# A change to a kernel

A Trainium2 kernel in raw Bass. Each change is traced through the code before it is run; then its result is given, and at the end why.

## The kernel

This version passes the check below. Parts that the changes do not touch are left out, as marked.

~~~python
from contextlib import ExitStack
import concourse.bass as bass
from concourse import mybir
ALU = mybir.AluOpType
ACT = mybir.ActivationFunctionType
AX = mybir.AxisListType
F32 = mybir.dt.float32
BF16 = mybir.dt.bfloat16
F16 = mybir.dt.float16
F8 = mybir.dt.float8e4
I32 = mybir.dt.int32
U32 = mybir.dt.uint32
U8 = mybir.dt.uint8
RMAX = bass.bass_isa.ReduceOp.max
ds = bass.ds
P = 128
F8_ONE = 56
EPS = 1e-5
SHIFT = 64.0
# ... lines 20 to 25 stand in the diff
        self.eng, self.sem, self.base, self.n = eng, sem, base, 0
    def then(self, ins):
        ins.then_inc(self.sem, 1)
        self.n += 1
    def wait(self):
        self.eng.wait_ge(self.sem, self.base + self.n)
def over(ap, shape, axis):
    return ap.unsqueeze(axis).to_broadcast(shape)
def build(nc, x, adj_t, g0_w, g0_b, g0_a, gate_w, gate_b, w1, w2, w3, g1_wt, g1_b,
          router_wt, router_b, f_w1, f_b1, f_w2, f_b2, out):
    N, D = x.shape
    NB = N // P
    E0, _, H0 = w1.shape
    E1 = router_wt.shape[1]
    H1 = f_w1.shape[1] // E1
    HC0 = H0 // P
    TOP = 2
    TILES = N * TOP // P + E0
    ROWS = TILES * P
    EH1 = E1 * H1
    KC1 = EH1 // P
# ... lines 47 to 54 stand in the diff
        def ps(name, shape, dt, ctx=whole):
            return ctx.enter_context(nc.psum_tensor(name, shape, dt))
        def sem(name):
            return whole.enter_context(nc.semaphore(name))
        equal_one = sb("equal_one", [P, NB, N], U8)
# ... lines 60 to 73 stand in the diff
            v.then(dve.reciprocal(t, root))
            v.wait()
            v.then(dve.tensor_tensor(t, t, var, ALU.mult))
            v.wait()
            v.then(dve.tensor_tensor(t, t, root, ALU.add))
            v.wait()
            v.then(dve.reciprocal(r, t))
            v.wait()
            v.then(dve.tensor_scalar(r, r, 2.0, None, ALU.mult))
        def row_norms(dve, v, var_ready, root_ready, arrived=None):
            Q = NB // 4
            for q in range(4):
                if arrived:
                    dve.wait_ge(arrived[q], 16)
                with dve.Fori(0, Q) as c:
                    dve.bn_stats(stats[:, ds(c + q * Q, 1), :], xs[:, ds(c + q * Q, 1), :]).then_inc(v.sem, 1)
            v.n += NB
            v.wait()
# ... lines 92 to 94 left out
            v.wait()
            v.then(dve.tensor_scalar(mean[:, :], mean[:, :], 0.5, None, ALU.mult))
            v.then(dve.tensor_tensor(tmp[2][:, :], tmp[2][:, :], tmp[2][:, :], ALU.mult))
            v.wait()
            v.then(dve.scalar_tensor_tensor(out=tmp[3][:, :], in0=tmp[2][:, :], scalar=D / 4.0, in1=tmp[3][:, :],
                                            op0=ALU.mult, op1=ALU.add))
            v.wait()
            dve.tensor_scalar(tmp[0][:, :], tmp[3][:, :], 1.0 / D, EPS, ALU.mult, ALU.add).then_inc(var_ready, 1)
            dve.wait_ge(root_ready, 1)
            inverse_root(dve, v, rstd[:, :], tmp[0][:, :], tmp[1][:, :], tmp[2][:, :])
            v.wait()
        attend_ctx = ExitStack()
        parts = sb("parts", [P, NB, V3], BF16, attend_ctx)
        with ExitStack() as ctx:
            G = 4
# ... lines 110 to 116 stand in the diff
            ha = sb("ha", [P, G, D], F32, ctx)
            values = sb("values", [P, NB, PART], F32, ctx)
            score = sb("score", [P, NB], F32, ctx)
            hsum = sb("hsum", [P, NB], F32, ctx)
            top = sb("top", [P, 2], F32, ctx)
            ps_t = ps("ps_t", [P, 2, G * P], F32, ctx)
            ps_v = ps("ps_v", [P, 2, G * D], F32, ctx)
            x_in = [sem(f"x_in{i}") for i in range(4)]
            w_in, zeroed, cleared = sem("w_in"), sem("zeroed"), sem("cleared")
            ids_ready, ids_zero = sem("ids_ready"), sem("ids_zero")
            v_a, var_ready, root_ready = sem("v_a"), sem("var_ready"), sem("root_ready")
            xn_ready, xt_ready, xt_copied = sem("xn_ready"), sem("xt_ready"), sem("xt_copied")
            val_ready, val_copied, hb_ready, h_ready = sem("val_ready"), sem("val_copied"), sem("hb_ready"), sem("h_ready")
            h_free = sem("h_free")
            local_top, all_top, weight_ready, high_ready, mid_ready = sem("local_top"), sem("all_top"), sem("weight_ready"), sem("high_ready"), sem("mid_ready")
            bias_ready = sem("bias_ready")
            with nc.Block() as block:
                @block.sync
                def _(sp):
                    q = NB // 4
                    for i in range(4):
                        sp.dma_start(xs[:, i * q:(i + 1) * q, :],
                                     x[i * q * P:(i + 1) * q * P, :].rearrange("(c p) d -> p c d", p=P)).then_inc(x_in[i], 16)
# ... lines 140 to 153 stand in the diff
                @block.scalar
                def _(act):
                    act.dma_start(w_sb[:, :], g0_w).then_inc(w_in, 16)
                    act.dma_start(b_bc[:, :], g0_b.partition_broadcast(P)).then_inc(w_in, 16)
# ... lines 158 to 164 stand in the diff
                        for k in range(2):
                            g = i * 2 + k
                            act.wait_ge(xt_ready, g + 1)
                            act.activation(xnt[:, k, :], ps_t[:, k, :], ACT.Copy).then_inc(xt_copied, 1)
                            act.wait_ge(val_ready, g + 1)
                            act.activation(values[:, ds(g * G, G), 0:D],
                                           ps_v[:, k, :].rearrange("p (c d) -> p c d", c=G), ACT.Copy).then_inc(val_copied, 1)
                            act.wait_ge(hb_ready, g + 1)
                            act.activation(h[:, k, :, :], h[:, k, :, :], ACT.Tanh).then_inc(h_ready, 1)
                    act.wait_ge(bias_ready, 1)
                    act.activation(values[:, :, D], score[:, :], ACT.Exp, bias=top[:, 0:1]).then_inc(weight_ready, 1)
                    act.wait_ge(high_ready, 1)
                    act.activation(parts[:, :, 0:PART], values[:, :, :], ACT.Copy).then_inc(high_ready, 1)
                    act.wait_ge(mid_ready, 1)
                    act.activation(parts[:, :, PART:2 * PART], values[:, :, :], ACT.Copy).then_inc(mid_ready, 1)
                    act.wait_ge(cleared, 16)
# ... lines 181 to 187 stand in the diff
                            pe.wait_ge(xn_ready, g + 1)
                            for c in range(G):
                                t = pe.transpose(ps_t[:, k, c * P:(c + 1) * P], xn[:, k, c, :], ident[:, :])
                            t.then_inc(xt_ready, 1)
                            pe.wait_ge(xt_copied, g + 1)
                            for c in range(G):
                                m = pe.matmul(ps_v[:, k, c * D:(c + 1) * D], xnt[:, k, c * P:(c + 1) * P], w_sb[:, :],
                                              start=True, stop=True)
                            m.then_inc(val_ready, 1)
                @block.vector
                def _(dve):
                    v = Steps(dve, v_a)
                    dve.memset(zeros[:, :], 0.0).then_inc(zeroed, 1)
                    row_norms(dve, v, var_ready, root_ready, x_in)
                    base = v.n
                    dve.wait_ge(w_in, 48)
                    STEPS = 1
                    with dve.Fori(0, NB // G // 2) as i:
                        for k in range(2):
# ... lines 207 to 213 left out
                            dve.tensor_tensor(h[:, k, :, :], values[:, ds(g * G, G), 0:D],
                                              over(b_bc[:, :], [P, G, D], 1), ALU.add).then_inc(hb_ready, 1)
                            dve.wait_ge(h_ready, g + 1)
# ... lines 217 to 219 left out
                            dve.wait_ge(v_a, g * STEPS + (base + 1))
                            dve.tensor_reduce(score[:, ds(g * G, G)], ha[:, :, :], AX.X, ALU.add).then_inc(h_free, 1)
# ... lines 222 to 225 left out
                    dve.tensor_scalar(top[:, 0:1], top[:, 1:2], -1.0, SHIFT, ALU.mult, ALU.add).then_inc(bias_ready, 1)
                    dve.wait_ge(weight_ready, 1)
                    v.then(dve.tensor_scalar(hsum[:, :], hsum[:, :], 0.0, None, ALU.not_equal))
                    v.wait()
                    v.then(dve.tensor_tensor(values[:, :, D], values[:, :, D], hsum[:, :], ALU.mult))
                    v.wait()
                    dve.wait_ge(val_copied, NB // G)
                    dve.tensor_tensor(values[:, :, 0:D], values[:, :, 0:D],
                                      values[:, :, D:PART].to_broadcast([P, NB, D]), ALU.mult).then_inc(high_ready, 1)
# ... lines 235 to 238 left out
        with ExitStack() as ctx:
# ... lines 240 to 248 left out
            UN = 6
            NH = 2 * NB
            with nc.Block() as block:
# ... lines 252 to 256 left out
                def _(sp):
                    for j in range(NST):
                        load(sp, j, j % NST, None)
                    with sp.Fori(0, NH // NST - 1) as i:
                        for s in range(NST):
                            load(sp, i * NST + (s + NST), s, i * NST + (s + 1))
                    for j in range(NH // NST * NST, NH):
                        load(sp, j, j % NST, j - NST + 1)
                @block.tensor
                def _(pe):
                    with pe.Fori(0, NB // 2) as i:
                        for k in range(2):
                            b = i * 2 + k
                            pe.wait_ge(mask_ready, b * 2 + 2)
                            pe.wait_ge(agg_free, b + 1)
                            pe.ldweights(ident16[:, :], tile_position=(0, 0))
                            for c in range(NB):
                                m = pe.matmul(ps_a[:, k, 0:V3], mask[k][:, c * P:(c + 1) * P].bitcast(F8), parts[:, c, :],
                                              start=(c == 0), stop=(c == NB - 1))
                            m.then_inc(agg_ready, 1)
                @block.vector
                def _(dve):
# ... lines 279 to 285 left out
                    def finish(b, k, n):
# ... lines 287 to 294 left out
                        row = xs[:, ds(b, 1), :].rearrange("p a d -> p (a d)")
# ... lines 296 to 314 left out
                def _(pool):
                    pool.wait_ge(agg_ready, NB)
                @block.scalar
                def _(act):
                    act.wait_ge(agg_ready, NB)
        attend_ctx.close()
# ... lines 321 to 326 stand in the diff
            gb = sb("gb", [P, E0], F32, ctx)
            falling = sb("falling", [P, E0], F32, ctx)
            tile_edge = sb("tile_edge", [P, NB], F32, ctx)
            tile_no = sb("tile_no", [1, TILES], F32, ctx)
            logit = sb("logit", [P, NB, E0], F32, ctx)
# ... lines 332 to 337 left out
            best = [sb(f"best{k}", [P, NB], F32, ctx) for k in range(TOP)]
            which = sb("which", [P, NB], F32, ctx)
# ... lines 340 to 345 left out
            texp = sb("texp", [1, TILES], F32, ctx)
            ps_t = ps("ps_t2", [P, 2, G * P], F32, ctx)
            ps_l = ps("ps_l", [P, NB * E0], F32, ctx)
            ps_rank = ps("ps_rank", [P, E0 * NB], F32, ctx)
            ps_count = ps("ps_count", [P, E0 * NB], F32, ctx)
# ... lines 351 to 357 stand in the diff
                    sp.dma_start(gw[:, :], gate_w).then_inc(gate_in, 16)
                    sp.dma_start(gb[:, :], gate_b.partition_broadcast(P)).then_inc(gate_in, 16)
                @block.gpsimd
                def _(pool):
                    exact = dict(allow_small_or_imprecise_dtypes=True)
                    pool.iota(falling[:, :], pattern=[[-1, E0]], base=E0, channel_multiplier=0, **exact).then_inc(iotas, 1)
                    pool.iota(tile_edge[:, :], pattern=[[P, NB]], base=0, channel_multiplier=0, **exact).then_inc(iotas, 1)
                    pool.iota(tile_no[:, :], pattern=[[1, TILES]], base=0, channel_multiplier=0, **exact).then_inc(iotas, 1)
                    pool.memset(keep[:, :, :], 1.0).then_inc(iotas, 1)
# ... lines 367 to 378 stand in the diff
                    act.activation(tmp[1][:, :], tmp[0][:, :], ACT.Sqrt).then_inc(root_ready, 1)
                    with act.Fori(0, NB // G // 2) as i:
                        for k in range(2):
                            act.wait_ge(xt_ready, i * 2 + (k + 1))
                            act.activation(xnt[:, k, :], ps_t[:, k, :], ACT.Copy).then_inc(xt_copied, 1)
                    act.wait_ge(gap_ready, 1)
                    act.activation(gates[:, 1, :], tmp[0][:, :], ACT.Exp).then_inc(ratio_ready, 1)
                @block.tensor
                def _(pe):
                    pe.wait_ge(gate_in, 32)
                    for g in range(NB // G):
                        k = g % 2
                        pe.wait_ge(xn_ready, g + 1)
                        for c in range(G):
                            t = pe.transpose(ps_t[:, k, c * P:(c + 1) * P], xn[:, g * G + c, :], ident[:, :])
                        t.then_inc(xt_ready, 1)
                        pe.wait_ge(xt_copied, g + 1)
                        for c in range(G):
                            b = g * G + c
# ... lines 398 to 403 stand in the diff
                    pe.matmul(ps_count[:, :], ones16[:, :], rhs, start=True, stop=True).then_inc(count_ready, 1)
                @block.vector
                def _(dve):
                    v = Steps(dve, v_c)
                    row_norms(dve, v, var_ready, root_ready)
                    with dve.Fori(0, NB // G) as g:
                        for c in range(G):
                            b = g * G + c
                            n = dve.tensor_scalar(xn[:, ds(b, 1), :].rearrange("p a d -> p (a d)"),
                                                  xs[:, ds(b, 1), :].rearrange("p a d -> p (a d)"),
# ... lines 414 to 420 stand in the diff
                                             over(gb[:, :], S3, 1), ALU.add))
                    v.wait()
                    for k in range(TOP):
                        v.then(dve.tensor_reduce(best[k][:, :], logit[:, :, :], AX.X, ALU.max))
                        v.wait()
                        v.then(dve.tensor_tensor(pick[:, :, :], logit[:, :, :], over(best[k][:, :], S3, 2), ALU.is_ge))
                        v.wait()
                        v.then(dve.tensor_tensor(pick[:, :, :], pick[:, :, :], over(falling[:, :], S3, 1), ALU.mult))
                        v.wait()
                        v.then(dve.tensor_reduce(which[:, :], pick[:, :, :], AX.X, ALU.max))
                        v.wait()
                        v.then(dve.tensor_tensor(hot[k][:, :, :], over(falling[:, :], S3, 1), over(which[:, :], S3, 2), ALU.is_equal))
                        v.wait()
                        if k == 0:
                            v.then(dve.scalar_tensor_tensor(out=logit[:, :, :], in0=hot[0][:, :, :], scalar=TOPK_LOW,
                                                            in1=logit[:, :, :], op0=ALU.mult, op1=ALU.add))
                            v.wait()
                    dve.tensor_tensor(both[:, :, :].rearrange("p e b -> p b e"), hot[0][:, :, :], hot[1][:, :, :], ALU.add)\
                       .then_inc(both_ready, 1)
                    dve.tensor_tensor(tmp[0][:, :], best[1][:, :], best[0][:, :], ALU.subtract).then_inc(gap_ready, 1)
                    dve.wait_ge(ratio_ready, 1)
                    v.then(dve.tensor_scalar(tmp[1][:, :], gates[:, 1, :], 1.0, None, ALU.add))
                    v.wait()
                    v.then(dve.reciprocal(gates[:, 0, :], tmp[1][:, :]))
                    v.wait()
                    v.then(dve.tensor_tensor(gates[:, 1, :], gates[:, 1, :], gates[:, 0, :], ALU.mult))
                    dve.wait_ge(count_ready, 1)
                    v.then(dve.tensor_tensor_scan(upto[:, :, :].rearrange("p e b -> p (e b)"), keep[:, :, :].rearrange("p e b -> p (e b)"),
                                                  ps_count[:, :], 0.0, ALU.mult, ALU.add))
                    v.wait()
                    v.then(dve.tensor_tensor(over_edge[:, :, :], upto[:, :, NB - 1:NB].to_broadcast([P, E0, NB]),
                                             over(tile_edge[:, :], [P, E0, NB], 1), ALU.is_gt))
                    v.wait()
# ... lines 454 to 456 left out
                    v.wait()
                    v.then(dve.tensor_tensor_scan(cum[:, :], ones_e[:, :], ntiles[:, :], 0.0, ALU.mult, ALU.add))
                    v.wait()
                    v.then(dve.tensor_tensor(first_row[:, :], cum[:, :], ntiles[:, :], ALU.subtract))
                    v.wait()
# ... lines 462 to 464 left out
                    v.wait()
                    v.then(dve.tensor_tensor(place[:, :, :], place[:, :, :], over(first_row[:, :], [P, E0, NB], 2), ALU.add))
                    v.wait()
                    for k in range(TOP):
                        v.then(dve.tensor_tensor(pick[:, :, :], hot[k][:, :, :], place[:, :, :].rearrange("p e b -> p b e"), ALU.mult))
# ... lines 470 to 476 stand in the diff
                    v.then(dve.tensor_reduce(texp[:, :], past[:, :, :], AX.X, ALU.add))
# ... lines 478 to 507 stand in the diff
                for s in range(UN):
                    step(s, s, s)
                with eng.Fori(1, TILES // UN) as i:
                    for j in range(UN):
# ... lines 512 to 617 stand in the diff
            with nc.Block() as block:
# ... lines 619 to 631 stand in the diff
                    act.activation(tmp[1][:, :], tmp[0][:, :], ACT.Sqrt).then_inc(root_ready, 1)
                    Q = NB // 4
                    for q in range(4):
                        c = slice(q * Q, (q + 1) * Q)
                        act.wait_ge(xn_ready, (q + 1) * Q)
                        act.activation(parts2[:, c, 0:D], xn[:, c, :], ACT.Copy).then_inc(high_ready, 1)
                @block.vector
# ... lines 639 to 649 stand in the diff
                    v.wait()
                    base = v.n
# ... lines 652 to 661 left out
                    for q in range(4):
                        c = slice(q * Q, (q + 1) * Q)
                        dve.wait_ge(high_ready, q + 1)
                        v.then(dve.tensor_tensor(parts2[:, c, D:2 * D], xn[:, c, :], parts2[:, c, 0:D], ALU.subtract))
        with ExitStack() as ctx:
# ... lines 667 to 686 left out
            xn = sb("xn3", [P, 2, 2, D], F16, ctx)
# ... lines 688 to 711 left out
            stored = [sem(f"stored_m{i}") for i in range(2)]
# ... lines 713 to 723 left out
            def runs(known, lag):
                return known is None or 0 <= known - lag < NB
            def has(known, lag, before):
                return known is None or known - lag >= before
            with nc.Block() as block:
                @block.sync
                def _(sp):
                    for n in wide:
                        sp.dma_start(raw[n][:, :], source[n]).then_inc(w_in, 16)
                    sp.dma_start(rb[:, :], router_b.partition_broadcast(P)).then_inc(w_in, 16)
                    sp.dma_start(fb1[:, :], f_b1).then_inc(w_in, 16)
                    def step(u, k, known):
                        if runs(known, 3):
                            sp.wait_ge(fin_ready, u - 2)
                            sp.dma_start(out.rearrange("(b p) d -> b p d", p=P)[ds(u - 3, 1), :, :].rearrange("b p d -> p (b d)"),
                                         fin[:, 1 - k, :]).then_inc(stored[1 - k], 16)
                    in_steps(sp, step)
                    sp.wait_ge(stored[0], NB // 2 * 16)
                    sp.wait_ge(stored[1], NB // 2 * 16)
                @block.gpsimd
                def _(pool):
# ... lines 745 to 751 left out
                    pool.affine_select(out=flat, in_=flat, compare_op=ALU.is_ge, fill=0.0, base=0,
                                       pattern=[[1, EH1]], channel_multiplier=-H1).then_inc(const_ready, 1)
                    pool.wait_ge(const_ready, 3)
                    pool.affine_select(out=flat, in_=flat, compare_op=ALU.is_gt, fill=0.0, base=H1,
                                       pattern=[[-1, EH1]], channel_multiplier=H1).then_inc(const_ready, 1)
# ... lines 757 to 765 left out
                def _(act):
# ... lines 767 to 807 left out
                def _(pe):
                    THREE = ((0, 0), (0, 1), (1, 0))
# ... lines 810 to 885 left out
                def _(dve):
# ... lines 887 to 892 left out
                    def step(u, k, known):
# ... lines 894 to 924 left out
                        if runs(known, 1):
                            row = xs[:, ds(u - 1, 1), :].rearrange("p a d -> p (a d)")
# ... lines 927 to 962 left out
                    def stored_upto(u, k, known):
                        if known is not None:
                            return (known - 3) // 2 * 16
                        return (u - k) * 8 + (k - 3) // 2 * 16
# ... lines 967 to 992 left out
        args.append(nc.dram_tensor(name, v.shape, mybir.dt.from_np(v.dtype), kind="ExternalInput").ap())
# ... lines 994 to 997 left out
~~~

## The check

Each version is built for the chip and then run in the instruction-level simulator with its race detector on. The run must end, and the outputs must be finite and agree with the reference within bounds. A version can fail by a data race, a semaphore race, a deadlock, NaN or inf, wrong values, a read of memory that it has not written, or a refusal by the build. The simulator fills memory that was never written with NaN and refuses most reads of bytes that still belong to an earlier tile.

## Change 1, to the kernel above

~~~diff
--- before.py
+++ after.py
@@ -20,6 +20,7 @@
 S_X = 4096.0
 S_W = 256.0
 S_H = 64.0
+S_E = 16.0
 NEVER = 2.0 ** 100
 class Steps:
     def __init__(self, eng, sem, base=0):
@@ -47,8 +48,10 @@
     V3 = 3 * (D + 1)
     V2 = 2 * D + 1
     PART = D + 1
-    sorted_x = nc.dram_tensor("sorted_x", (ROWS, D), F32).ap()
-    sorted_y = nc.dram_tensor("sorted_y", (ROWS, D), F32).ap()
+    HALF_ROW = D // 2
+    ROW = D + 2
+    sorted_x = nc.dram_tensor("sorted_x", (ROWS, ROW), F32).ap()
+    expert_rows = nc.dram_tensor("expert_rows", (1 + TOP * N, D), F32).ap()
     with ExitStack() as whole:
         def sb(name, shape, dt, ctx=whole):
             return ctx.enter_context(nc.sbuf_tensor(name, shape, dt))
@@ -60,14 +63,13 @@
         xs = sb("xs", [P, NB, D], F32)
         ident = sb("ident", [P, P], F32)
         ident16 = sb("ident16", [P, P], F16)
-        before = sb("before", [P, P], BF16)
-        ones16 = sb("ones16", [P, P], BF16)
         stats = sb("stats", [P, NB, 6], F32)
         mean = sb("mean", [P, NB], F32)
         rstd = sb("rstd", [P, NB], F32)
         tmp = [sb(f"tmp{i}", [P, NB], F32) for i in range(4)]
         pos = sb("pos", [P, TOP, NB], U32)
         gates = sb("gates", [P, TOP, NB], F32)
+        row_ids = sb("row_ids", [P, TOP, NB], U32)
         tile_w12 = sb("tile_w12", [1, TILES], I32)
         tile_w3 = sb("tile_w3", [1, TILES], I32)
         def inverse_root(dve, v, r, var, root, t):
@@ -110,7 +112,7 @@
             w_sb = sb("w_sb", [P, D], F32, ctx)
             b_bc = sb("b_bc", [P, D], F32, ctx)
             a_bc = sb("a_bc", [P, D], F32, ctx)
-            zeros = sb("zeros", [P, D], F32, ctx)
+            zeros = sb("zeros", [P, ROW], F32, ctx)
             xn = sb("xn", [P, 2, G, D], F32, ctx)
             xnt = sb("xnt", [P, 2, G * P], F32, ctx)
             h = sb("h", [P, 2, G, D], F32, ctx)
@@ -140,14 +142,10 @@
                 @block.gpsimd
                 def _(pool):
                     pool.memset(ident[:, :], 0.0).then_inc(ids_zero, 1)
-                    pool.memset(before[:, :], 1.0).then_inc(ids_zero, 1)
-                    pool.memset(ones16[:, :], 1.0).then_inc(ids_zero, 1)
-                    pool.wait_ge(ids_zero, 3)
+                    pool.wait_ge(ids_zero, 1)
                     pool.affine_select(out=ident[:, :], in_=ident[:, :], compare_op=ALU.not_equal, fill=1.0,
                                        base=0, pattern=[[-1, P]], channel_multiplier=1).then_inc(ids_ready, 1)
-                    pool.affine_select(out=before[:, :], in_=before[:, :], compare_op=ALU.is_gt, fill=0.0,
-                                       base=0, pattern=[[1, P]], channel_multiplier=-1).then_inc(ids_ready, 1)
-                    pool.wait_ge(ids_ready, 2)
+                    pool.wait_ge(ids_ready, 1)
                     pool.tensor_copy(ident16[:, :], ident[:, :]).then_inc(ids_ready, 1)
                     pool.wait_ge(local_top, 1)
                     pool.partition_all_reduce(top[:, 1:2], top[:, 0:1], P, RMAX).then_inc(all_top, 1)
@@ -158,7 +156,7 @@
                     act.dma_start(a_bc[:, :], g0_a.rearrange("d a -> (a d)").partition_broadcast(P)).then_inc(w_in, 16)
                     act.wait_ge(zeroed, 1)
                     act.dma_start(sorted_x.rearrange("(t p) d -> p t d", p=P),
-                                  over(zeros[:, :], [P, TILES, D], 1)).then_inc(cleared, 16)
+                                  over(zeros[:, :], [P, TILES, ROW], 1)).then_inc(cleared, 16)
                     act.wait_ge(var_ready, 1)
                     act.activation(tmp[1][:, :], tmp[0][:, :], ACT.Sqrt).then_inc(root_ready, 1)
                     with act.Fori(0, NB // G // 2) as i:
@@ -181,7 +179,7 @@
                 @block.tensor
                 def _(pe):
                     pe.wait_ge(w_in, 48)
-                    pe.wait_ge(ids_ready, 3)
+                    pe.wait_ge(ids_ready, 2)
                     with pe.Fori(0, NB // G // 2) as i:
                         for k in range(2):
                             g = i * 2 + k
@@ -321,6 +319,8 @@
         with ExitStack() as ctx:
             G = 4
             TOPK_LOW = -3e38
+            before = sb("before", [P, P], BF16, ctx)
+            ones16 = sb("ones16", [P, P], BF16, ctx)
             xn = sb("xn_rows", [P, NB, D], F32, ctx)
             xnt = sb("xnt_r", [P, 2, G * P], F32, ctx)
             gw = sb("gw", [P, E0], F32, ctx)
@@ -351,7 +351,7 @@
             v_c, var_ready, root_ready = sem("v_c"), sem("var_ready2"), sem("root_ready2")
             gate_in, xn_ready, xt_ready, xt_copied = sem("gate_in"), sem("xn_ready2"), sem("xt_ready2"), sem("xt_copied2")
             iotas, logit_ready, gap_ready, ratio_ready = sem("iotas"), sem("logit_ready"), sem("gap_ready"), sem("ratio_ready")
-            both_ready, count_ready, pos_ready, scattered = sem("both_ready"), sem("count_ready"), sem("pos_ready"), sem("scattered")
+            both_ready, count_ready = sem("both_ready"), sem("count_ready")
             with nc.Block() as block:
                 @block.sync
                 def _(sp):
@@ -367,12 +367,14 @@
                     pool.memset(ones_e[:, :], 1.0).then_inc(iotas, 1)
                     pool.wait_ge(iotas, 5)
                     pool.memset(keep[:, :, 0:1], 0.0).then_inc(iotas, 1)
-                    pool.wait_ge(pos_ready, 2)
-                    for c in range(NB):
-                        for k in range(TOP):
-                            pool.indirect_dma_start(out=sorted_x, out_offset=bass.IndirectOffsetOnAxis(ap=pos[:, k, c:c + 1], axis=0),
-                                                    in_=xn[:, c, :], in_offset=None).then_inc(scattered, 16)
-                    pool.wait_ge(scattered, 16 * TOP * NB)
+                    pool.memset(before[:, :], 1.0).then_inc(iotas, 1)
+                    pool.memset(ones16[:, :], 1.0).then_inc(iotas, 1)
+                    pool.wait_ge(iotas, 8)
+                    pool.affine_select(out=before[:, :], in_=before[:, :], compare_op=ALU.is_gt, fill=0.0,
+                                       base=0, pattern=[[1, P]], channel_multiplier=-1).then_inc(iotas, 1)
+                    pool.iota(row_ids[:, :, :].rearrange("p k b -> p (k b)"), pattern=[[P, TOP * NB]], base=1,
+                              channel_multiplier=1).then_inc(iotas, 1)
+                    pool.wait_ge(iotas, 10)
                 @block.scalar
                 def _(act):
                     act.wait_ge(var_ready, 1)
@@ -398,6 +400,7 @@
                             m = pe.matmul(ps_l[:, b * E0:(b + 1) * E0], xnt[:, k, c * P:(c + 1) * P], gw[:, :],
                                           start=True, stop=True)
                         m.then_inc(logit_ready, 1)
+                    pe.wait_ge(iotas, 10)
                     pe.wait_ge(both_ready, 1)
                     rhs = both[:, :, :].rearrange("p e b -> p (e b)")
                     pe.matmul(ps_rank[:, :], before[:, :], rhs, start=True, stop=True)
@@ -414,7 +417,7 @@
                                                   mean[:, ds(b, 1)], rstd[:, ds(b, 1)], ALU.subtract, ALU.mult)
                         n.then_inc(xn_ready, 1)
                     S3 = [P, NB, E0]
-                    dve.wait_ge(iotas, 6)
+                    dve.wait_ge(iotas, 10)
                     dve.wait_ge(gate_in, 32)
                     dve.wait_ge(logit_ready, NB // G)
                     v.then(dve.tensor_tensor(logit[:, :, :], ps_l[:, :].rearrange("p (b e) -> p b e", e=E0),
@@ -470,7 +473,7 @@
                         v.wait()
                         v.then(dve.tensor_reduce(best[k][:, :], pick[:, :, :], AX.X, ALU.add))
                         v.wait()
-                        dve.tensor_copy(pos[:, k, :], best[k][:, :]).then_inc(pos_ready, 1)
+                        v.then(dve.tensor_copy(pos[:, k, :], best[k][:, :]))
                     S = [1, TILES, E0]
                     v.then(dve.tensor_tensor(past[:, :, :], over(tile_no[:, :], S, 2), over(cum[0:1, :], S, 1), ALU.is_ge))
                     v.wait()
@@ -478,30 +481,95 @@
                     v.wait()
                     v.then(dve.tensor_scalar(texp[:, :], texp[:, :], float(E0 - 1), None, ALU.min))
                     v.wait()
-                    v.then(dve.tensor_scalar(tile_w12[:, :], texp[:, :], float(2 * H0), None, ALU.mult))
-                    v.then(dve.tensor_scalar(tile_w3[:, :], texp[:, :], float(HC0 * D), None, ALU.mult))
-                    v.wait()
+                    v.then(dve.tensor_scalar(tile_w12[:, :], texp[:, :], float(4 * H0), None, ALU.mult))
+                    v.then(dve.tensor_scalar(tile_w3[:, :], texp[:, :], float(2 * HC0 * D), None, ALU.mult))
+                    v.then(dve.tensor_scalar(rstd[:, :], rstd[:, :], S_X, None, ALU.mult))
+                    v.wait()
+        expert_ctx = ExitStack()
+        w12 = sb("w12", [P, E0, 2, 2 * H0], F16, expert_ctx)
+        w3s = sb("w3s", [P, E0, 2, HC0 * D], F16, expert_ctx)
         with ExitStack() as ctx:
-            UN = 4
-            w12 = sb("w12", [P, E0, 2 * H0], F32, ctx)
-            w3s = sb("w3s", [P, E0, HC0, D], F32, ctx)
-            xt = sb("xt", [P, UN, D], F32, ctx)
-            xT = sb("xT", [P, 2, P], F32, ctx)
-            gate_act = sb("gate_act", [P, 2, H0], F32, ctx)
-            hid = sb("hid", [P, 2, H0], F32, ctx)
-            hT = sb("hT", [P, 2, H0], F32, ctx)
+            R = 4
+            normed = sb("normed", [P, D], F32, ctx)
+            row = sb("row", [P, R, TOP, ROW], F32, ctx)
+            raw12 = sb("raw12", [P, 2, 2 * H0], F32, ctx)
+            raw3 = sb("raw3", [P, 2, HC0 * D], F32, ctx)
+            raw_in = [sem(f"raw_in{i}") for i in range(2)]
+            high_made, low_made = sem("high_made"), sem("low_made")
+            n_ready, pair_ready, rows_ready = sem("n_ready"), sem("pair_ready"), sem("rows_ready")
+            scattered = [sem(f"scattered{i}") for i in range(R)]
+            with nc.Block() as block:
+                @block.sync
+                def _(sp):
+                    for e in range(E0):
+                        if e >= 2:
+                            sp.wait_ge(low_made, 2 * (e - 1))
+                        sp.dma_start(raw12[:, e % 2, 0:H0], w1[e, :, :]).then_inc(raw_in[e % 2], 16)
+                        sp.dma_start(raw12[:, e % 2, H0:2 * H0], w2[e, :, :]).then_inc(raw_in[e % 2], 16)
+                        sp.dma_start(raw3[:, e % 2, :].rearrange("p (c o) -> p c o", c=HC0),
+                                     w3[e, :, :].rearrange("(c p) o -> p c o", p=P)).then_inc(raw_in[e % 2], 16)
+                @block.gpsimd
+                def _(pool):
+                    for c in range(NB):
+                        pool.wait_ge(rows_ready, c + 1)
+                        pool.wait_ge(pair_ready, c * 3 + 3)
+                        for k in range(TOP):
+                            pool.indirect_dma_start(out=sorted_x, out_offset=bass.IndirectOffsetOnAxis(ap=pos[:, k, c:c + 1], axis=0),
+                                                    in_=row[:, c % R, k, :], in_offset=None).then_inc(scattered[c % R], 16)
+                    for r in range(R):
+                        pool.wait_ge(scattered[r], 16 * TOP * NB // R)
+                @block.scalar
+                def _(act):
+                    for c in range(NB):
+                        act.wait_ge(pair_ready, c * 3 + 1)
+                        act.activation(row[:, c % R, 1, 0:D].bitcast(F16), row[:, c % R, 0, 0:D].bitcast(F16), ACT.Copy).then_inc(rows_ready, 1)
+                        if c % 2 == 0:
+                            e = c // 2
+                            act.wait_ge(raw_in[e % 2], 48 * (e // 2 + 1))
+                            act.activation(w12[:, e, 0, :], raw12[:, e % 2, :], ACT.Copy, scale=S_W).then_inc(high_made, 1)
+                            act.activation(w3s[:, e, 0, :], raw3[:, e % 2, :], ACT.Copy, scale=S_W).then_inc(high_made, 1)
+                @block.vector
+                def _(dve):
+                    for c in range(NB):
+                        if c >= 1:
+                            dve.wait_ge(pair_ready, c * 3 - 2)
+                        dve.tensor_scalar(normed[:, :], xs[:, c, :], mean[:, c:c + 1], rstd[:, c:c + 1],
+                                          ALU.subtract, ALU.mult).then_inc(n_ready, 1)
+                        if c >= R:
+                            dve.wait_ge(scattered[c % R], 16 * TOP * (c // R))
+                        dve.tensor_scalar(row[:, c % R, 0, 0:HALF_ROW].bitcast(F16), xs[:, c, :], mean[:, c:c + 1], rstd[:, c:c + 1],
+                                          ALU.subtract, ALU.mult).then_inc(n_ready, 1)
+                        dve.wait_ge(n_ready, c * 2 + 2)
+                        dve.tensor_tensor(row[:, c % R, 0, HALF_ROW:D].bitcast(F16), normed[:, :], row[:, c % R, 0, 0:HALF_ROW].bitcast(F16), ALU.subtract)\
+                           .then_inc(pair_ready, 1)
+                        dve.tensor_copy(row[:, c % R, :, D:D + 1].bitcast(U32), row_ids[:, :, c:c + 1]).then_inc(pair_ready, 1)
+                        dve.tensor_copy(row[:, c % R, :, D + 1:ROW], gates[:, :, c:c + 1]).then_inc(pair_ready, 1)
+                        if c % 2 == 0:
+                            e = c // 2
+                            dve.wait_ge(high_made, 2 * e + 1)
+                            dve.scalar_tensor_tensor(out=w12[:, e, 1, :], in0=raw12[:, e % 2, :], scalar=S_W, in1=w12[:, e, 0, :],
+                                                     op0=ALU.mult, op1=ALU.subtract).then_inc(low_made, 1)
+                            dve.wait_ge(high_made, 2 * e + 2)
+                            dve.scalar_tensor_tensor(out=w3s[:, e, 1, :], in0=raw3[:, e % 2, :], scalar=S_W, in1=w3s[:, e, 0, :],
+                                                     op0=ALU.mult, op1=ALU.subtract).then_inc(low_made, 1)
+        with ExitStack() as ctx:
+            UN = 8
+            HP = 4
+            xt = sb("xt", [P, UN, ROW], F32, ctx)
+            xT = sb("xT", [P, 2, 2, P], F16, ctx)
+            hid = sb("hid", [P, 2, HC0 * P], F32, ctx)
+            hT = sb("hT", [P, HP, 2, HC0 * P], F16, ctx)
             y = sb("y", [P, 2, D], F32, ctx)
-            ps_x = ps("ps_x", [P, 2, 512], F32, ctx)
+            ps_x = ps("ps_x", [P, 2, 2 * 512], F16, ctx)
             ps_h = ps("ps_h", [P, 2, 512], F32, ctx)
-            ps_ht = ps("ps_ht", [P, 2, 512], F32, ctx)
             ps_y = ps("ps_y", [P, 2, 512], F32, ctx)
-            w_in = [sem(f"w_in_e{i}") for i in range(3)]
             row_in = [sem(f"row_in{i}") for i in range(UN)]
             stored = [sem(f"stored{i}") for i in range(2)]
             tx_ready, x_copied, h_ready, gated, hid_ready = sem("tx_ready"), sem("x_copied"), sem("h_ready_e"), sem("gated"), sem("hid_ready")
-            ht_ready, ht_copied, y_ready, y_copied = sem("ht_ready"), sem("ht_copied"), sem("y_ready"), sem("y_copied")
-            w12f = w12[:, :, :].rearrange("p e n -> p (e n)")
-            w3f = w3s[:, :, :, :].rearrange("p e c n -> p (e c n)")
+            high_ready, hp_ready, y_ready, y_scaled = sem("high_ready_e"), sem("hp_ready_e"), sem("y_ready"), sem("y_scaled")
+            w12f = w12[:, :, :, :].rearrange("p e t n -> p (e t n)")
+            w3f = w3s[:, :, :, :].rearrange("p e t n -> p (e t n)")
+            THREE = ((0, 0), (0, 1), (1, 0))
             LAST = TILES + 3
             assert TILES % UN == 0
             def in_steps(eng, step):
@@ -512,106 +580,118 @@
                         step(i * UN + j, j, None)
                 for s in range(TILES, LAST):
                     step(s, s % UN, s)
-            def runs(s, known, lag):
+            def runs(known, lag):
                 return known is None or 0 <= known - lag < TILES
+            def has(known, lag, before):
+                return known is None or known - lag >= before
             with nc.Block() as block:
                 @block.sync
                 def _(sp):
-                    sp.dma_start(w12[:, :, 0:H0], w1.rearrange("e d h -> d e h")).then_inc(w_in[0], 16)
-                    sp.dma_start(w12[:, :, H0:2 * H0], w2.rearrange("e d h -> d e h")).then_inc(w_in[1], 16)
-                    for c in range(HC0):
-                        sp.dma_start(w3s[:, :, c, :], w3[:, c * P:(c + 1) * P, :].rearrange("e p o -> p e o")).then_inc(w_in[2], 16)
                     def load(s, j, known):
-                        if not runs(s, known, 0):
+                        if not runs(known, 0):
                             return
                         if known is None:
-                            sp.wait_ge(tx_ready, s - (UN - 1))
+                            sp.wait_ge(stored[j % 2], (s - j) * 8 - 16 * (UN // 2) + 16 * (j // 2 + 1))
                         sp.dma_start(xt[:, j, :], sorted_x.rearrange("(t p) d -> t p d", p=P)[ds(s, 1), :, :]
                                      .rearrange("t p d -> p (t d)")).then_inc(row_in[j], 16)
                     in_steps(sp, load)
                 @block.gpsimd
                 def _(pool):
-                    pool.wait_ge(y_copied, TILES)
+                    for t in range(TILES):
+                        pool.wait_ge(y_scaled, t + 1)
+                        pool.indirect_dma_start(out=expert_rows, out_offset=bass.IndirectOffsetOnAxis(ap=xt[:, t % UN, D:D + 1].bitcast(U32), axis=0),
+                                                in_=y[:, t % 2, :], in_offset=None).then_inc(stored[t % 2], 16)
+                    pool.wait_ge(stored[0], TILES // 2 * 16)
+                    pool.wait_ge(stored[1], TILES // 2 * 16)
                 @block.scalar
                 def _(act):
                     def step(s, j, known):
-                        if runs(s, known, 0):
+                        if runs(known, 0):
                             k = j % 2
                             act.wait_ge(tx_ready, s + 1)
-                            act.activation(xT[:, k, :], ps_x[:, k, 0:P], ACT.Copy).then_inc(x_copied, 1)
-                        if runs(s, known, 1):
+                            if has(known, 0, 2):
+                                act.wait_ge(h_ready, s - 1)
+                            act.activation(xT[:, k, :, :], ps_x[:, k, 0:2 * P], ACT.Copy).then_inc(x_copied, 1)
+                        if runs(known, 1):
                             k = (j - 1) % 2
                             act.wait_ge(h_ready, s)
-                            act.activation(gate_act[:, k, :], ps_h[:, k, 0:H0], ACT.Silu).then_inc(gated, 1)
-                        if runs(s, known, 3):
-                            k = (j - 3) % 2
-                            act.wait_ge(y_ready, s - 2)
-                            if known is None or known - 3 >= 2:
-                                act.wait_ge(stored[k], stored_upto(s, j, known))
-                            act.activation(y[:, k, :], ps_y[:, k, 0:D], ACT.Copy).then_inc(y_copied, 1)
-                            act.wait_ge(y_copied, s - 2)
-                            act.dma_start(sorted_y.rearrange("(t p) d -> t p d", p=P)[ds(s - 3, 1), :, :]
-                                          .rearrange("t p d -> p (t d)"), y[:, k, :]).then_inc(stored[k], 16)
-                    def stored_upto(s, j, known):
-                        if known is not None:
-                            return (known - 3) // 2 * 16
-                        return (s - j) * 8 + (j - 3) // 2 * 16
+                            if has(known, 1, 2):
+                                act.wait_ge(hp_ready, s - 2)
+                            act.activation(hid[:, k, :], ps_h[:, k, 0:H0], ACT.Silu, scale=1.0 / (S_X * S_W)).then_inc(gated, 1)
+                        if runs(known, 2):
+                            k = (j - 2) % 2
+                            act.wait_ge(hid_ready, s - 1)
+                            if has(known, 2, HP):
+                                act.wait_ge(y_ready, s - (HP + 1))
+                            act.activation(hT[:, (j - 2) % HP, 0, :], hid[:, k, :], ACT.Copy).then_inc(high_ready, 1)
                     in_steps(act, step)
-                    act.wait_ge(stored[0], TILES // 2 * 16)
-                    act.wait_ge(stored[1], TILES // 2 * 16)
                 @block.tensor
                 def _(pe):
                     def row_round(s, j, known):
                         return (known // UN + 1) * 16 if known is not None else (s - j) * (16 // UN) + 16
                     def step(s, j, known):
-                        if runs(s, known, 0):
+                        if runs(known, 0):
                             pe.wait_ge(row_in[j], row_round(s, j, known))
-                            pe.transpose(ps_x[:, j % 2, 0:P], xt[:, j, :], ident[:, :]).then_inc(tx_ready, 1)
-                        if runs(s, known, 1):
+                            if has(known, 0, 2):
+                                pe.wait_ge(x_copied, s - 1)
+                            for a in range(2):
+                                t = pe.transpose(ps_x[:, j % 2, a * P:(a + 1) * P], xt[:, j, a * HALF_ROW:(a + 1) * HALF_ROW].bitcast(F16), ident16[:, :])
+                            t.then_inc(tx_ready, 1)
+                        if runs(known, 1):
                             k = (j - 1) % 2
-                            if known == 1:
-                                for w in w_in:
-                                    pe.wait_ge(w, 16 if w is not w_in[2] else 16 * HC0)
-                            off = pe.value_load(tile_w12[0:1, ds(s - 1, 1)], min_val=0, max_val=(E0 - 1) * 2 * H0)
+                            off = pe.value_load(tile_w12[0:1, ds(s - 1, 1)], min_val=0, max_val=(E0 - 1) * 4 * H0)
                             pe.wait_ge(x_copied, s)
-                            pe.matmul(ps_h[:, k, :], xT[:, k, :], w12f[:, ds(off, 2 * H0)], start=True, stop=True).then_inc(h_ready, 1)
-                        if runs(s, known, 2):
-                            k = (j - 2) % 2
-                            pe.wait_ge(hid_ready, s - 1)
+                            if has(known, 1, 2):
+                                pe.wait_ge(hid_ready, s - 2)
+                            for c in range(2 * HC0):
+                                for a, b in THREE:
+                                    m = pe.matmul(ps_h[:, k, c * P:(c + 1) * P], w12f[:, ds(off + (a * 2 * H0 + c * P), P)], xT[:, k, b, :],
+                                                  start=(a + b == 0), stop=(a == 1))
+                            m.then_inc(h_ready, 1)
+                        if runs(known, 3):
+                            k = (j - 3) % 2
+                            off = pe.value_load(tile_w3[0:1, ds(s - 3, 1)], min_val=0, max_val=(E0 - 1) * 2 * HC0 * D)
+                            pe.wait_ge(hp_ready, s - 2)
+                            if has(known, 3, 2):
+                                pe.wait_ge(y_scaled, s - 4)
                             for c in range(HC0):
-                                t = pe.transpose(ps_ht[:, k, c * P:(c + 1) * P], hid[:, k, c * P:(c + 1) * P], ident[:, :])
-                            t.then_inc(ht_ready, 1)
-                        if runs(s, known, 3):
-                            k = (j - 3) % 2
-                            off = pe.value_load(tile_w3[0:1, ds(s - 3, 1)], min_val=0, max_val=(E0 - 1) * HC0 * D)
-                            pe.wait_ge(ht_copied, s - 2)
-                            if known is None or known - 3 >= 2:
-                                pe.wait_ge(y_copied, s - 4)
-                            for c in range(HC0):
-                                m = pe.matmul(ps_y[:, k, 0:D], hT[:, k, c * P:(c + 1) * P], w3f[:, ds(off + c * D, D)],
-                                              start=(c == 0), stop=(c == HC0 - 1))
+                                for a, b in THREE:
+                                    m = pe.matmul(ps_y[:, k, 0:D], hT[:, (j - 3) % HP, a, c * P:(c + 1) * P],
+                                                  w3f[:, ds(off + (b * HC0 * D + c * D), D)],
+                                                  start=(c + a + b == 0), stop=(c + a == HC0))
                             m.then_inc(y_ready, 1)
                     in_steps(pe, step)
                 @block.vector
                 def _(dve):
                     def step(s, j, known):
-                        if runs(s, known, 1):
+                        if runs(known, 1):
                             k = (j - 1) % 2
                             dve.wait_ge(gated, s)
-                            dve.tensor_tensor(hid[:, k, :], gate_act[:, k, :], ps_h[:, k, H0:2 * H0], ALU.mult).then_inc(hid_ready, 1)
-                        if runs(s, known, 2):
-                            k = (j - 2) % 2
-                            dve.wait_ge(ht_ready, s - 1)
-                            if known is None or known - 2 >= 2:
-                                dve.wait_ge(y_ready, s - 3)
-                            dve.tensor_copy(hT[:, k, :], ps_ht[:, k, 0:H0]).then_inc(ht_copied, 1)
+                            dve.scalar_tensor_tensor(out=hid[:, k, :], in0=ps_h[:, k, H0:2 * H0], scalar=S_E / (S_X * S_W),
+                                                     in1=hid[:, k, :], op0=ALU.mult, op1=ALU.mult).then_inc(hid_ready, 1)
+                        if runs(known, 2):
+                            dve.wait_ge(high_ready, s - 1)
+                            dve.tensor_tensor(hT[:, (j - 2) % HP, 1, :], hid[:, (j - 2) % 2, :], hT[:, (j - 2) % HP, 0, :], ALU.subtract)\
+                               .then_inc(hp_ready, 1)
+                        if runs(known, 3):
+                            k = (j - 3) % 2
+                            dve.wait_ge(y_ready, s - 2)
+                            if has(known, 3, 2):
+                                dve.wait_ge(stored[k], stored_upto(s, j, known))
+                            dve.tensor_scalar(y[:, k, :], ps_y[:, k, 0:D], xt[:, (j - 3) % UN, D + 1:ROW],
+                                              1.0 / (S_W * S_E), ALU.mult, ALU.mult).then_inc(y_scaled, 1)
+                    def stored_upto(s, j, known):
+                        if known is not None:
+                            return (known - 3) // 2 * 16
+                        return (s - j) * 8 + (j - 3) // 2 * 16
                     in_steps(dve, step)
+        expert_ctx.close()
         mean_ctx = ExitStack()
         parts2 = sb("parts2", [P, NB, V2], F16, mean_ctx)
         with ExitStack() as ctx:
             rows = sb("rows", [P, TOP, NB, D], F32, ctx)
             v_d, var_ready, root_ready = sem("v_d"), sem("var_ready3"), sem("root_ready3")
-            gathered = [sem(f"gathered{i}") for i in range(NB)]
+            gathered = [sem(f"gathered{i}") for i in range(8)]
             xn_ready, high_ready, bias_in = sem("xn_ready3"), sem("high_ready3"), sem("bias_in")
             wb = sb("wb", [P, D], F32, ctx)
             xn = rows[:, 0, :, :]
@@ -619,13 +699,12 @@
                 @block.sync
                 def _(sp):
                     sp.dma_start(wb[:, :], g1_b.partition_broadcast(P)).then_inc(bias_in, 16)
-                @block.gpsimd
-                def _(pool):
-                    for c in range(NB):
+                    for q in range(len(gathered)):
+                        c = NB // len(gathered)
                         for k in range(TOP):
-                            pool.indirect_dma_start(out=rows[:, k, c, :], out_offset=None, in_=sorted_y,
-                                                    in_offset=bass.IndirectOffsetOnAxis(ap=pos[:, k, c:c + 1], axis=0))\
-                                .then_inc(gathered[c], 16)
+                            lo = 1 + k * N + q * c * P
+                            sp.dma_start(rows[:, k, q * c:(q + 1) * c, :],
+                                         expert_rows[lo:lo + c * P, :].rearrange("(c p) d -> p c d", p=P)).then_inc(gathered[q], 16)
                 @block.scalar
                 def _(act):
                     act.wait_ge(var_ready, 1)
@@ -639,11 +718,11 @@
                 def _(dve):
                     v = Steps(dve, v_d)
                     v.then(dve.memset(parts2[:, :, 2 * D:V2], 1.0))
-                    for c in range(NB):
-                        dve.wait_ge(gathered[c], 16 * TOP)
+                    for q in range(len(gathered)):
+                        c = slice(q * NB // len(gathered), (q + 1) * NB // len(gathered))
+                        dve.wait_ge(gathered[q], 16 * TOP)
                         for k in range(TOP):
-                            v.then(dve.scalar_tensor_tensor(out=xs[:, c, :], in0=rows[:, k, c, :], scalar=gates[:, k, c:c + 1],
-                                                            in1=xs[:, c, :], op0=ALU.mult, op1=ALU.add))
+                            v.then(dve.tensor_tensor(xs[:, c, :], xs[:, c, :], rows[:, k, c, :], ALU.add))
                             v.wait()
                     row_norms(dve, v, var_ready, root_ready)
                     v.then(dve.tensor_scalar(rstd[:, :], rstd[:, :], S_X, None, ALU.mult))
~~~

### Trace

1. Hunks in order.
 - Constants and DRAM: `S_E`, `HALF_ROW`, `ROW = D + 2`; `sorted_x` widened, `sorted_y` replaced by `expert_rows` of 1 + TOP·N rows.
 - SBUF: `before` and `ones16` move to the router scope; `row_ids` is added; `zeros` becomes ROW wide.
 - First block: Pool counts drop to `ids_zero` 1 and `ids_ready` 2.
 - Router: scatter and `pos_ready` removed, `iotas` rises to 10, tile offsets doubled, `rstd` scaled by S_X.
 - New prep block: F16 high/low rows, scatter, weight split.
 - Expert block: UN 8, F16 PSUM `ps_x`, transposed first matmul, indirect store.
 - Mean block: plain loads, eight `gathered` semaphores, unweighted add.

2. First block counts. `ids_zero` gets one memset and is waited at 1. `ids_ready` gets the select (1) and the `ident16` copy (2); the tensor queue waits for 2. The clear reads `zeros` after `zeroed`, and the DVE memset covers `zeros[:, :]`. This closes.

3. Router counts. Five increments come from falling, tile_edge, tile_no, keep and ones_e; then keep's first column 6, before 7, ones16 8. Pool waits 8, the select gives 9, `row_ids` gives 10. PE waits 10 before it reads `before` and `ones16`; DVE waits 10. All increments are Pool's, and 10 is the total. The id is 1 + p + 128(k·NB + c). The later load begins at `1 + k * N + q * c * P`, the same numbering.

4. Are `pos`, `rstd` and the offsets complete at block end? `pos` now counts through `v`, and the last `v.wait()` follows the `rstd` scaling. Strides `4 * H0` and `2 * HC0 * D` match the layouts [E0, 2, 2·H0] and [E0, 2, HC0·D]. Yes.

5. Sizes. Dividing c by 2 for e implies E0 = NB/2; NB = 16, N = 2048, E0 = 8 gives TILES = 40, divisible by UN = 8. D = 128 and H0 = 256 fit the 512-wide PSUM slots. The setup lines giving these are not printed, so the sizes are inferred.

6. Prep block, row slots. Per c, `pair_ready` gains 3: low half, ids, gates. ACT waits c·3+1, which is the low half of c. Pool waits c·3+3 and `rows_ready` c+1. For c = 4, DVE waits `scattered[0]` ≥ 32, both scatters of c = 0, before writing slot 0; ACT's write follows through `pair_ready`. For c = 1, `normed` is overwritten after `pair_ready` ≥ 1, the low half of c = 0. At c = 15 the waits are 46 and 48. The final 16·2·16/4 = 128 per semaphore equals eight DMAs. ACT fills k = 1 columns 0..D while DVE fills D and D+1: disjoint.

7. Weights. `raw_in` receives 48 per expert; e = 2 reloads slot 0 after `low_made` ≥ 2, both low halves of e = 0, and each low follows its high. At e = 7 sync waits 12, the two halves of experts 0 to 5. ACT and DVE reach e on even c, so no cycle: DVE at c = 4 waits for scatters of c = 0, which need only earlier ACT work.

8. Do the F16 values overflow? A normalised value is at most about √127, times 4096 about 46,000, below F16's 65,504. An F16 pair viewed as F32 is NaN only if the upper half is already non-finite. Closed.

9. Expert PSUM. `ps_x` is 1024 F16 = 2 KiB per slot, one bank; `ps_h` and `ps_y` are one bank per slot: six in all. The F16 transposes write 128 contiguous elements, an even run on a word boundary, as the Trainium skill's PSUM page requires. In `ps_h` each column group runs start, middle, stop before the next one starts, so clearing the bank's written bits harms nothing. For `ps_y`, start is c=a=b=0 and stop is c=1, a=1, since HC0 = 2.

10. Expert handoffs at s = 8, j = 0. PE transposes into slot 0 after `x_copied` ≥ 7 (tile 6). mm1 for tile 7 waits `x_copied` ≥ 8 and `hid_ready` ≥ 6 (tile 5, same slot). ACT overwrites xT slot 0 after `h_ready` ≥ 7. Silu for tile 7 waits `hp_ready` ≥ 6, the last reader of hid slot 1. hT for tile 6 goes to slot 2 after `y_ready` ≥ 3 (tile 2). mm2 for tile 5 waits `hp_ready` ≥ 6 and `y_scaled` ≥ 4 (tile 3). DVE and ACT both read `ps_h`, but DVE waits `gated`, so the bank is never shared. Each wait is met by the same or an earlier step, so no cycle appears; steps 40 to 42 only drain.

11. xt reuse. Load s = 8 waits `stored[0]` ≥ 64 − 64 + 16 = 16, tile 0's scatter; s = 15 waits `stored[1]` ≥ 64, tiles 1, 3, 5, 7; s = 39, j = 7 asks 256 − 64 + 64 = 256, sixteen odd tiles through tile 31. The scatter follows the gate read, which follows the transpose. y's guard at s = 8 is 64 − 32 = 32: tiles 1 and 3 before tile 5. A second scatter on one semaphore therefore starts after the previous one landed, and no wait is met by mixed counts.

12. Could concurrent scatters collide? Padding rows of `sorted_x` are zero, so their U32 index is 0 and they all write `expert_rows` row 0. Tiles t and t+1 use different y slots and may be in flight together, both naming row 0. The Trainium skill's DMA page says scatter indices repeated within one DMA keep one writer's data. Row 0 is never read, as loads start at row 1, so values survive. Whether the detector reports this write pair is not settled by the printed code; the earlier scatters were also unordered, but with distinct rows. The question stays open.

13. Operand shapes. `act.activation(xT[:, k, :, :], ps_x[:, k, 0:2 * P], ACT.Copy)` has a [P,2,128] output and a [P,256] input. Element counts agree and the output is contiguous; only a builder shape rule could object, and none is printed. PE's two `value_load` calls per step over longer unrolled code are another unshown limit.

14. Arithmetic. up·S_E/(S_X·S_W) times Silu of the rescaled gate, then 1/(S_W·S_E) and the gate column: the scales cancel. a and b select the three high/low products. Mean block: `gathered[q]` gets two DMAs, waited at 32; xs gains rows for k = 0, then `v.wait()`, then k = 1. All rows 1..2N were scattered, with Pool waiting 320 on both semaphores.

15. Weighing. No wait or slot comes out wrong. The riskiest access is the shared row 0 of `expert_rows`, whose values are protected by `lo = 1 + k * N + q * c * P`; the reshaped activation output comes next. The forecast is a pass, with a race report on row 0 as the main alternative.

Verdict before the run: it passes the check (chance of passing: 67 in 100).

### Result

The version failed with a data race.

~~~text
RaceCondition: Single-core race (core 0)
WRITE(expert_rows) without proper synchronization with prior op WRITE(expert_rows) that updates stored0 to 576, but this WRITE only waited on stored0 >= 560. Both are SDMA packets (numbered per (queue, engine) ring, over the whole run, in the order their producers registered them): prior is packets on SWDGE queue 0 (qPoolDynamic) engines 8,9,10,11,12,13,14,15 (#134 on engine 0); current is packets on SWDGE queue 0 (qPoolDynamic) engines 8,9,10,11,12,13,14,15 (#135 on engine 0): the two DMAs spray these bytes over their engines differently (or the simulator does not know which engine moves whic [cut]
Prior Instruction I-2574 :  PL DMACopy out=[dt.float32@expert_rows_set:[[128, 8193], [1, 128]]] in=[dt.float32@y_set:[[256, 128], [1, 128]], dt.uint32@xt_set+908:[[1040, 128], [1, 1]], R[Pool_last_index_2572]] queue=qPoolDynamic mode=Copy oob_is_err=True cce_op=AluOpType.bypass single_packet=False ant_dge_precooked=False  update:S[stored0]+=16
Current Instruction I-2578 :  PL DMACopy out=[dt.float32@expert_rows_set:[[128, 8193], [1, 128]]] in=[dt.float32@y_set+128:[[256, 128], [1, 128]], dt.uint32@xt_set+1038:[[1040, 128], [1, 1]], R[Pool_last_index_2576]] queue=qPoolDynamic mode=Copy oob_is_err=True cce_op=AluOpType.bypass single_packet=False ant_dge_precooked=False  update:S[stored1]+=16
~~~

## Trying a fix

Step 12 left this open. The prior write is tile 70, raising `stored0` to 576; the current one is tile 71, incrementing `stored1`, with only tile 68's 560 behind it. Both name row 0. Pool must wait for each scatter before issuing the next. The message is cut.

~~~diff
--- before.py
+++ after.py
@@ -600,4 +600,6 @@
                     for t in range(TILES):
                         pool.wait_ge(y_scaled, t + 1)
+                        if t >= 1:
+                            pool.wait_ge(stored[(t - 1) % 2], (t + 1) // 2 * 16)
                         pool.indirect_dma_start(out=expert_rows, out_offset=bass.IndirectOffsetOnAxis(ap=xt[:, t % UN, D:D + 1].bitcast(U32), axis=0),
                                                 in_=y[:, t % 2, :], in_offset=None).then_inc(stored[t % 2], 16)
~~~

For tile 71 the new wait asks `stored[0]` for 72 // 2 * 16 = 576, exactly tile 70's full count, so successive writes of row 0 are ordered. Tile 1 asks 16 of `stored[0]`, tile 2 asks 16 of `stored[1]`. Each wait needs only a scatter already issued, so no cycle arises, and the next increment of that semaphore follows the wait. The remaining risk is a fault in the last tiles or the mean block that the race hid. Chance of passing: 88 in 100.

The patched version passed the check.

The run confirms that ordering Pool's scatters ends the race report and that the change then passes; it was not run on a chip. The patch cures the fault but adds more order than needed: scatters with no common row wait too, and their overlap is given up. "Pool must wait" is too strong: padding ids that give adjacent tiles different dummy rows, set where `sorted_x` is cleared, should also part them, since the guard on `y` already orders tiles two apart; that was not run. The message names the tensor and not the row: that both tiles name row 0 follows from the zero ids of the padding rows, since every other id is distinct.

## Why change 1 failed

The rule is the check's: unordered writes of the same memory are a race, read later or not. Before the change, each tile's plain store to `sorted_y` had its own rows. By the code, only the checker objects to this pair: the Trainium skill's DMA page says a repeated index keeps one writer's data within a DMA, and whichever write lands, the code never reads the dummy row. Not run on a chip.

The trace in hindsight. Step 12 reached the cause but left open whether the detector reports the pair. The check fails a version by a data race and names no exception for unread bytes, so step 15 should have forecast the race. Counting would have made it certain, taking whole tiles per expert: `TILES = N * TOP // P + E0` leaves E0·128 padding rows, while tails hold at most 127 per expert, so at least one tile is all padding. If exactly one is, the last non-empty expert's tail still holds at least E0 − 1 padding rows, so the last two tiles always collide.

Step 5's N, NB, E0 and TILES were inferred, and are false. The message's 8193 rows give N = 4096 and NB = 32; `e = c // 2` then gives E0 = 16 and TILES = 80. Hence step 6 ends at waits 94 and 96 with 256 per semaphore, step 7's last wait is 28, step 10 drains at 80 to 82, step 11's last load asks 576, and step 14's stores reach 640. None of these changes a closure, and the patched version passed with them.

To carry over. When a change scatters padded tiles by stored ids, check what id the padding rows carry and whether successive scatters are ordered: without that order, a shared dummy row is a race to the checker even if nothing reads it.
